# A change to a kernel

A Trainium2 kernel in raw Bass. Each change is traced through the code before it is run; then its result is given, and at the end why.

## The inputs

From the reference program:

~~~python
kernel_name = 'mk_decoder_postln_d1_seqx_r8_eb86b8'
~~~

The reference program's inputs, by name, type and shape:

~~~text
x: float32 [8, 128, 512]
ctx_4096: float32 [8, 128, 512]
mask_1x1xSxS2_ff0: float32 [1, 1, 128, 128]
L0_attn_w_in: float32 [1284, 512]
L0_attn_conv_w: float32 [768, 4]
L0_attn_conv_b: float32 [768]
L0_attn_A_log: float32 [4]
L0_attn_D: float32 [4]
L0_attn_dt_bias: float32 [4]
L0_attn_w_out: float32 [512, 512]
L0_attn_ln1_w: float32 [512]
L0_attn_ln2_w: float32 [512]
L0_attn_gate_w: float32 [1792, 512]
L0_attn_up_w: float32 [1792, 512]
L0_attn_down_w: float32 [512, 1792]
L0_xattn_Wq: float32 [4096, 512]
L0_xattn_Wk: float32 [1024, 512]
L0_xattn_Wv: float32 [1024, 512]
L0_xattn_Wo: float32 [512, 4096]
L0_xattn_q_norm_w: float32 [128]
L0_xattn_k_norm_w: float32 [128]
L0_ffn_router_w: float32 [4, 512]
L0_ffn_A: float32 [4, 16, 512]
L0_ffn_B: float32 [4, 512, 16]
~~~

## The kernel

This version passes the check below. Parts that the changes do not touch are left out, as marked.

~~~python
from contextlib import ExitStack
import concourse.bass as bass
from concourse import mybir
B, L, DM = 8, 128, 512
P = 128
KT = DM // P
HALF = 4
NTOK = HALF * L
NH, DSTATE, DCONV = 4, 128, 4
NCONV = 6
NPIECE = NCONV + NH
INTER = 1792
MLP_IT = INTER // (2 * P)
GROUPS, GH, HD = 8, 4, 128
NE, RANK = 4, 16
EPS = 1e-5
LORA_SCALE = 4.0
ATANH_TERMS = 8
def build_program(nc, x, ctx_t, mask, consts, chan, rows, w_dt, w_in, w_out, w_gu, w_dn,
                  w_q, w_kv, w_o, w_ra, w_b, out):
    fp32 = mybir.dt.float32
    f32r = mybir.dt.float32r
    bf16 = mybir.dt.bfloat16
    ALU = mybir.AluOpType
    ACT = mybir.ActivationFunctionType
    X = mybir.AxisListType.X
    ctx = ExitStack()
    with ctx:
        def sb(where, name, shape, dt=fp32):
            return where.enter_context(nc.sbuf_tensor(name, shape, dt))
        def sem(name):
            return ctx.enter_context(nc.semaphore(name))
        def f32(ap):
            return ap.bitcast(fp32)
        act_hi = sb(ctx, "act_hi", [P, KT, B * L], f32r)
        act_lo = sb(ctx, "act_lo", [P, KT, B * L], f32r)
        res = sb(ctx, "res", [P, B, DM])
# ... lines 38 to 107 left out
            bl_sb = sb(m, "bl_sb", [NE * RANK, DM])
            cmp_m = sb(m, "cmp_m", [P, 2, NE, NE])
            lg = sb(m, "lg", [P, B, NE])
            c1 = sb(m, "c1", [P, B, NE, NE])
            c2 = sb(m, "c2", [P, B, NE, NE])
            rank_t = sb(m, "rank_t", [P, B, NE])
            lmax = sb(m, "lmax", [P, B])
            ge = sb(m, "ge", [P, B, NE])
            gsum = sb(m, "gsum", [P, B])
            mid = sb(m, "mid", [P, B, NE, RANK])
            midt = sb(m, "midt", [NE * RANK, B, P])
        bank = [ctx.enter_context(nc.psum_tensor(f"bank{i}", [P, 512], fp32)) for i in range(8)]
# ... lines 120 to 165 left out
        s_mm, s_done, max_done, p_exp, p_rec, p_norm = (sem("s_mm"), sem("s_done"), sem("max_done"),
                                                        sem("p_exp"), sem("p_rec"), sem("p_norm"))
        pt_mm, pthi_done, ptlo_done = sem("pt_mm"), sem("pthi_done"), sem("ptlo_done")
        pv_mm, othi_done, otlo_done = sem("pv_mm"), sem("othi_done"), sem("otlo_done")
        d_mm, d_add = sem("d_mm"), sem("d_add")
        f_x2t, ra_mm, lg_done, f_exp, mid_done = (sem("f_x2t"), sem("ra_mm"), sem("lg_done"),
                                                  sem("f_exp"), sem("mid_done"))
        mt_mm, mt_ev, dl_mm, dl_add = sem("mt_mm"), sem("mt_ev"), sem("dl_mm"), sem("dl_add")
        block = ctx.enter_context(nc.Block())
        OUT_COL = 0
        DN_COL, GU_COL = 2048, 3072
        WKV_COL = 0
        WQ_COL = [1024, 1536, 3072, 3584]
        OUT_BANK = [6, 6, 6, 6, 6, 7, 6, 7]
        WQ_SLOT = [1, 3, 4, 5]
        WO_COL = [2048, 2560, 4096, 4608]
        RAC = NE + NE * RANK
        def mamba_raw(p):
            return raw_b[:, (p - 4) * 512:(p - 3) * 512] if 4 <= p < 8 else raw_a[:, p % 8 * 512:(p % 8 + 1) * 512]
        @block.sync
        def _(sp_eng):
            def load_x(b):
                sp_eng.dma_start(res[:, b, :], x[b]).then_inc(ld_x[b], 16)
            def load_win(p):
                if p >= 8:
                    sp_eng.wait_ge(win_l, p - 7)
                sp_eng.dma_start(mamba_raw(p), w_in[p]).then_inc(ld_win[p % 8], 16)
# ... lines 193 to 217 left out
            def load_ctx(i):
                if i >= 2:
                    sp_eng.wait_ge(cx_l, i - 1)
                sp_eng.dma_start(raw_b[:, 1024 + i % 2 * 512:1536 + i % 2 * 512],
                                 ctx_t[i // 2, :, i % 2 * 512:(i % 2 + 1) * 512]).then_inc(ld_ctx[i % 2], 16)
            load_ctx(0)
            load_ctx(1)
            def load_xre(n):
                sp_eng.dma_start(xre[:, n * HALF:(n + 1) * HALF, :],
                                 x[n * HALF:(n + 1) * HALF].rearrange("b l d -> l b d")).then_inc(ld_xre[n], 16)
            def next_mlp(c):
                sp_eng.wait_ge(dn_l, 2 * c + 2)
                sp_eng.dma_start(raw_b[:, 0:1024], w_dn[bass.ds(c + 1, 1)].rearrange("a p n -> (a p) n"))\
                    .then_inc(ld_dn, 16)
                sp_eng.wait_ge(gu_l, 4 * c + 4)
                sp_eng.dma_start(raw_a[:, :], w_gu[bass.ds(c + 1, 1)].rearrange("a p n -> (a p) n"))\
                    .then_inc(ld_gu, 16)
# ... lines 235 to 256 left out
            sp_eng.dma_start(ra_sb[:, :, :], w_ra).then_inc(ld_lora[0], 16)
            sp_eng.dma_start(bl_sb[:, :], w_b).then_inc(ld_lora[1], 16)
            def next_group(g):
                sp_eng.wait_ge(wq_l, 4 * g + 4)
# ... lines 261 to 270 left out
            for b in range(B):
                sp_eng.wait_ge(n_x, 33 + b)
                sp_eng.dma_start(out[b], res[:, b, :]).then_inc(st_out, 16)
            sp_eng.wait_ge(st_out, 16 * B)
        @block.tensor
        def _(pe):
            mm = nc.tensor.matmul
            def mm3(o, l_hi, l_lo, r_hi, r_lo, first, last):
                mm(o, l_hi, r_hi, start=first, stop=False)
                mm(o, l_hi, r_lo, start=False, stop=False)
                return mm(o, l_lo, r_hi, start=False, stop=last)
            def norm_t(i, banks):
                pe.wait_ge(n_x, i + 1)
                if i >= 2:
                    pe.wait_ge(n_lo, i - 1)
                for k in range(KT):
                    t = nc.tensor.transpose(banks[i % 2][:, k * P:(k + 1) * P],
                                            xn[:, i % 2, k * P:(k + 1) * P], ident)
                t.then_inc(n_t, 1)
# ... lines 290 to 316 left out
            def dt_turn(n):
                pe.wait_ge(dt_ev, n + 1)
                for j in range(HALF):
                    t = nc.tensor.transpose(bank[6][:, j * NH:(j + 1) * NH], dt_row[:, j * L:(j + 1) * L],
                                            ident[0:NH, 0:NH])
                t.then_inc(dt_t, 1)
            def ssm1(b):
# ... lines 324 to 329 left out
                if b:
                    pe.wait_ge(exp_done, b)
                mm(bank[2][:, :], strict, md[:, b % 2, :, :], start=True, stop=True).then_inc(cum_mm, 1)
                if b >= 2:
                    pe.wait_ge(att_done, b - 1)
                mm(bank[3 + b % 2][:, :], xbc[:, n, 1, tok], xbc[:, n, 2:6, tok], start=True, stop=True).then_inc(sc_mm, 1)
            def ssm2(b):
                pe.wait_ge(att_done, b + 1)
                pe.wait_ge(xt_ev, b + 1)
                if b:
                    pe.wait_ge(y1_done, b)
                mm(bank[5][:, :], xtok[:, b % 2, :], att[:, :, :], start=True, stop=True).then_inc(y_mm, 1)
            def out_step(b):
                pe.wait_ge(wout_l, 4)
# ... lines 344 to 346 left out
                elif b:
                    pe.wait_ge(o_add, b if b < 6 else b - 1)
                for k in range(NH):
                    c0 = OUT_COL + k * 512
# ... lines 351 to 492 left out
            def ss_step(g, n, h):
                i = 8 * g + 4 * n + h
                pe.wait_ge(qsq_done, i + 1)
                if not (isinstance(g, int) and i == 0):
                    pe.wait_ge(qv_done, i)
                for j in range(HALF):
                    t = mm(bank[7][:, j:j + 1], qsq[:, j * L:(j + 1) * L], ones[:, :], start=True, stop=True)
                t.then_inc(ss_mm, 1)
            def kt_step(g, n):
                pe.wait_ge(kn_done, 2 * g + n + 1)
                wait_bank(g, 5 * n + 4)
                for j in range(HALF):
                    t = nc.tensor.transpose(bank[(5 * n + 4) % 2][:, j * P:(j + 1) * P], kraw[:, j, :], ident)
                t.then_inc(kt_mm, 1)
            def s_step(g, jj):
                n, j = jj // HALF, jj % HALF
                t_i = 8 * g + jj
                pe.wait_ge(q_ev, 8 * g + 4 * n + 4)
                pe.wait_ge(kt_ev, 2 * g + n + 1)
                if not (isinstance(g, int) and t_i == 0):
                    pe.wait_ge(s_done, t_i)
                tok = slice(j * L, (j + 1) * L)
                for h in range(GH):
                    t = mm(bank[3][:, h * L:(h + 1) * L], q_t[:, n, h, tok], k_t[:, n, tok],
                           start=True, stop=True)
                t.then_inc(s_mm, 1)
            def pt_step(g, jj):
                t_i = 8 * g + jj
                pe.wait_ge(p_norm, t_i + 1)
                if not (isinstance(g, int) and t_i == 0):
                    pe.wait_ge(ptlo_done, t_i)
                for h in range(GH):
                    t = nc.tensor.transpose(bank[4][:, h * L:(h + 1) * L], pb[:, jj % 2, h, :], ident)
                t.then_inc(pt_mm, 1)
            def pv_step(g, jj):
                t_i = 8 * g + jj
                pe.wait_ge(ptlo_done, t_i + 1)
                if not (isinstance(g, int) and t_i == 0):
                    pe.wait_ge(otlo_done, t_i)
                n, j = jj // HALF, jj % HALF
                mm3(bank[5][:, :], v_hi[:, n, j, :], v_lo[:, n, j, :], pt_hi[:, :], pt_lo[:, :], True, True)\
                    .then_inc(pv_mm, 1)
            def d_step(g, jj):
                t_i = 8 * g + jj
                pe.wait_ge(otlo_done, t_i + 1)
                if not (isinstance(g, int) and t_i == 0):
                    pe.wait_ge(d_add, t_i)
                for h in range(GH):
                    hs = slice(h * L, (h + 1) * L)
                    c0 = WO_COL[h]
                    if jj == 0:
                        pe.wait_ge(wo_l, 4 * g + h + 1)
                    t = mm3(bank[6][:, :], ot_hi[:, hs], ot_lo[:, hs], w_hi[:, c0:c0 + 512],
                            w_lo[:, c0:c0 + 512], h == 0, h == GH - 1)
                t.then_inc(d_mm, 1)
            def slot(g, jj, produce, before=True):
                n, j = jj // HALF, jj % HALF
                pg, pn = (g, 1) if n == 0 else (g + 1, 0)
                if produce:
                    if j == 0:
                        kv_step(pg, pn, 0)
                    q_step((pg, pn), j)
                    if j == 3:
                        kt_step(pg, pn)
                if j < 3:
                    s_step(g, jj + 1)
                if produce and j < 3:
                    kv_step(pg, pn, j + 1)
                pt_step(g, jj)
                if before:
                    d_step(*((g, jj - 1) if jj else (g - 1, 7)))
                if produce:
                    ss_step(pg, pn, j)
                pv_step(g, jj)
                if j == 3 and produce:
                    s_step(pg, 4 * pn)
# ... lines 569 to 582 left out
            with pe.Fori(0, GROUPS - 1) as g:
                for jj in range(1, 8):
                    slot(g, jj, True)
                slot(g + 1, 0, True)
            def lora_in(b):
                if b == 0:
                    pe.wait_ge(ld_lora[0], 16)
                pe.wait_ge(f_x2t, b + 1)
                o = bank[(2, 7)[b // 4]]
                for k in range(KT):
                    t = mm(o[:, b % 4 * RAC:(b % 4 + 1) * RAC], x2t[:, b % 2, k, :], ra_sb[:, k, :],
                           start=(k == 0), stop=(k == KT - 1))
                t.then_inc(ra_mm, 1)
            def f_norm_t(i):
                pe.wait_ge(n_x, i + 1)
                if i >= 26:
                    pe.wait_ge(f_x2t, i - 25)
                for k in range(KT):
                    t = nc.tensor.transpose(tb[i % 2][:, k * P:(k + 1) * P], res[:, i - 24, k * P:(k + 1) * P],
                                            ident)
                t.then_inc(n_t, 1)
            def mt_step(i):
                pe.wait_ge(mid_done, i + 1)
                for b in range(4 * i, 4 * i + 4):
                    t = nc.tensor.transpose(bank[(2, 7)[i]][0:NE * RANK, b % 4 * P:(b % 4 + 1) * P],
                                            mid[:, b, :, :].rearrange("p e r -> p (e r)"), ident)
                t.then_inc(mt_mm, 1)
            def dl_step(b):
                if b == 0:
                    pe.wait_ge(ld_lora[1], 16)
                    pe.wait_ge(s_done, 64)
                    pe.wait_ge(d_add, 64)
                pe.wait_ge(mt_ev, b // 4 + 1)
                if b >= 2:
                    pe.wait_ge(dl_add, b - 1)
                mm(bank[(3, 6)[b % 2]][:, :], midt[:, b, :], bl_sb[:, :], start=True, stop=True)\
                    .then_inc(dl_mm, 1)
            last = GROUPS - 1
            for jj in range(1, 4):
                slot(last, jj, True)
            pe.wait_ge(kt_ev, 16)
            pe.wait_ge(qv_done, 64)
            slot(last, 4, False)
            f_norm_t(24)
            f_norm_t(25)
            slot(last, 5, False)
            lora_in(0)
            f_norm_t(26)
            lora_in(1)
            f_norm_t(27)
            slot(last, 6, False)
            lora_in(2)
            f_norm_t(28)
            lora_in(3)
            slot(last, 7, False)
            f_norm_t(29)
            lora_in(4)
            d_step(last, 7)
            mt_step(0)
            f_norm_t(30)
            lora_in(5)
            lora_in(6)
            f_norm_t(31)
            lora_in(7)
            for b in range(4):
                dl_step(b)
            mt_step(1)
            for b in range(4, 8):
                dl_step(b)
        @block.scalar
        def _(act):
            A = nc.scalar.activation
            def square(i):
                if i < 8:
                    act.wait_ge(ld_x[i], 16)
                else:
                    act.wait_ge(o_add, i - 7)
                if i >= 1:
                    act.wait_ge(n_ssq, i)
                A(junk[:, :], res[:, i % 8, :], ACT.Square, accum_out=stat[:, i:i + 1]).then_inc(n_ssq, 1)
            def norm_hi(i, banks):
                act.wait_ge(n_t, i + 1)
                b = i % 8
                A(act_hi[:, :, b * L:(b + 1) * L], banks[i % 2][:, :].rearrange("p (k n) -> p k n", k=KT),
                  ACT.Copy).then_inc(n_hi, 1)
            def win_hi(p):
                act.wait_ge(ld_win[p % 8], 16 * (p // 8 + 1))
                A(w_hi[:, p * 512:(p + 1) * 512], mamba_raw(p), ACT.Copy).then_inc(win_h, 1)
# ... lines 671 to 708 left out
            def conv_tanh(q):
                act.wait_ge(conv_c, q + 1)
                if q >= 2:
                    act.wait_ge(conv_out, q - 1)
                A(th[:, 1 + q % 2, :], cbuf[:, q % 3, :], ACT.Tanh).then_inc(conv_th, 1)
            def dt_evac(n):
                act.wait_ge(dt_mm, n + 1)
                if n:
                    act.wait_ge(dt_t, n)
                A(dt_row[:, :], bank[6][0:NH, :], ACT.Copy).then_inc(dt_ev, 1)
            def dt_exp(n):
                act.wait_ge(dt_a, n + 1)
                A(sp[:, 2, :], sp[:, 1, :], ACT.Exp).then_inc(dt_exp_done, 1)
            def x_evac(b):
                act.wait_ge(xt_mm, b + 1)
                if b >= 2:
                    act.wait_ge(y_mm, b - 1)
                A(xtok[:, b % 2, :], bank[7][:, 0:P], ACT.Copy).then_inc(xt_ev, 1)
# ... lines 727 to 735 left out
            def y_split(b):
                act.wait_ge(y1_done, b + 1)
                if b >= 4:
                    act.wait_ge(o_mm, b - 3)
                A(y_hi[:, b % 4, :, :], yb[:, b % 2, :, :], ACT.Copy).then_inc(yhi_done, 1)
# ... lines 741 to 796 left out
            def wout_hi(k):
                if k == 0:
                    act.wait_ge(ld_wout, 16)
                    act.wait_ge(in_mm, 14)
                A(w_hi[:, OUT_COL + k * 512:OUT_COL + (k + 1) * 512], raw_b[:, k * 512:(k + 1) * 512],
                  ACT.Copy).then_inc(wout_h, 1)
# ... lines 803 to 825 left out
            def dn_hi(c, i):
                act.wait_ge(ld_dn, 16 * c + 16)
                if not (isinstance(c, int) and c == 0):
                    act.wait_ge(o_mm, 8 + 8 * c)
                A(w_hi[:, DN_COL + i * 512:DN_COL + (i + 1) * 512], raw_b[:, i * 512:(i + 1) * 512],
                  ACT.Copy).then_inc(dn_h, 1)
# ... lines 832 to 851 left out
            def silu(c, m_i):
                act.wait_ge(gu_mm, 4 * c + m_i + 1)
                if not (isinstance(c, int) and 4 * c + m_i < 2):
                    act.wait_ge(h_done, 4 * c + m_i - 1)
                A(sg[:, m_i % 2, :], bank[(2, 4)[m_i % 2]][:, :], ACT.Silu).then_inc(silu_done, 1)
            def h_split(c, m_i):
                act.wait_ge(h_done, 4 * c + m_i + 1)
                if not (isinstance(c, int) and c == 0):
                    act.wait_ge(o_mm, 8 + 8 * c - 4 + 4 * (m_i // 2))
                k, n = m_i % 2, m_i // 2
                A(h_hi[:, k, n * NTOK:(n + 1) * NTOK], hb[:, m_i % 2, :], ACT.Copy).then_inc(hhi_done, 1)
            def ctx_split(i):
                act.wait_ge(ld_ctx[i % 2], 16 * (i // 2 + 1))
                if i == 0:
                    act.wait_ge(o_mm, 8)
                    act.wait_ge(n_x, 16)
                A(ctx_hi[:, i // 2, i % 2 * 512:(i % 2 + 1) * 512],
                  raw_b[:, 1024 + i % 2 * 512:1536 + i % 2 * 512], ACT.Copy).then_inc(cx_h, 1)
# ... lines 870 to 901 left out
            def wq_hi(g, h):
                act.wait_ge(ld_q, 16 * g + 16)
                if isinstance(g, int) and g == 0:
                    act.wait_ge(*((o_mm, 8) if h < 2 else (gu_mm, 4 * MLP_IT)))
                else:
                    act.wait_ge(q_mm, 8 * g - 4 + h + 1)
                A(w_hi[:, WQ_COL[h]:WQ_COL[h] + 512], raw_a[:, h * 512:(h + 1) * 512],
                  ACT.Copy).then_inc(wq_h, 1)
# ... lines 910 to 942 left out
            def kt_evac(g, n):
# ... lines 944 to 949 left out
                A(k_t[:, n, :], bank[(5 * n + 4) % 2][:, :], ACT.Copy, scale=qk_w[:, 0:1]).then_inc(kt_ev, 1)
            def softmax_exp(g, jj):
                t_i = 8 * g + jj
                act.wait_ge(max_done, t_i + 1)
                for h in range(GH):
                    t = A(pb[:, jj % 2, h, :], pb[:, jj % 2, h, :], ACT.Exp, bias=nmax[:, jj % 2, h:h + 1],
                          accum_out=psum_[:, jj % 2, h:h + 1])
                t.then_inc(p_exp, 1)
            def pt_evac(g, jj):
                act.wait_ge(pt_mm, 8 * g + jj + 1)
                if not (isinstance(g, int) and 8 * g + jj == 0):
                    act.wait_ge(pv_mm, 8 * g + jj)
                A(pt_hi[:, :], bank[4][:, :], ACT.Copy).then_inc(pthi_done, 1)
            def ot_evac(g, jj):
                act.wait_ge(pv_mm, 8 * g + jj + 1)
                if not (isinstance(g, int) and 8 * g + jj == 0):
                    act.wait_ge(d_mm, 8 * g + jj)
                A(ot_hi[:, :], bank[5][:, :], ACT.Copy).then_inc(othi_done, 1)
            def slot(g, jj, produce, refill=True):
                n, j = jj // HALF, jj % HALF
                pg, pn = (g, 1) if n == 0 else (g + 1, 0)
                if produce and j == 0:
                    kv_evac(pg, pn, 0)
                if j == 0:
                    softmax_exp(g, jj)
                if produce:
                    q_evac(pg, pn, j)
                    if j == 3:
                        kt_evac(pg, pn)
                if produce and j < 3:
                    kv_evac(pg, pn, j + 1)
                pt_evac(g, jj)
                if j < 3:
                    softmax_exp(g, jj + 1)
                if refill and jj in WQ_SLOT:
                    wq_hi(g + 1, WQ_SLOT.index(jj))
                if jj == 0 and not (isinstance(g, int) and g == 0):
                    for h in range(GH):
                        wo_hi(g, h)
                if refill and jj == 2:
                    wkv_hi(g + 1, 0)
                    wkv_hi(g + 1, 1)
                ot_evac(g, jj)
            def res_copy(i):
                act.wait_ge(n_x, i + 1)
                A(res[:, i - 16, :], xn[:, i % 2, :], ACT.Copy).then_inc(res_x, 1)
            for i in range(16, 20):
                res_copy(i)
# ... lines 998 to 1010 left out
            with act.Fori(0, GROUPS - 1) as g:
                for jj in range(1, 8):
                    slot(g, jj, True)
                slot(g + 1, 0, True, refill=False)
            def x2_evac(b):
                act.wait_ge(n_t, 25 + b)
                if b >= 2:
                    act.wait_ge(ra_mm, b - 1)
                A(x2t[:, b % 2, :, :], tb[b % 2][:, :].rearrange("p (k n) -> p k n", k=KT), ACT.Copy)\
                    .then_inc(f_x2t, 1)
            def gate_exp(i):
                act.wait_ge(lg_done, i + 1)
                A(ge[:, 4 * i:4 * i + 4, :], ge[:, 4 * i:4 * i + 4, :], ACT.Exp).then_inc(f_exp, 1)
            def mt_evac(i):
                act.wait_ge(mt_mm, i + 1)
                A(midt[:, 4 * i:4 * i + 4, :], bank[(2, 7)[i]][0:NE * RANK, :].rearrange("p (b n) -> p b n", b=4),
                  ACT.Copy).then_inc(mt_ev, 1)
            last = GROUPS - 1
            for jj in range(1, 4):
                slot(last, jj, True, refill=False)
            slot(last, 4, False, refill=False)
            x2_evac(0)
            x2_evac(1)
            slot(last, 5, False, refill=False)
            x2_evac(2)
            x2_evac(3)
            slot(last, 6, False, refill=False)
            x2_evac(4)
            slot(last, 7, False, refill=False)
            x2_evac(5)
            gate_exp(0)
            mt_evac(0)
            x2_evac(6)
            x2_evac(7)
            gate_exp(1)
            mt_evac(1)
        @block.gpsimd
        def _(pool):
            TT = nc.gpsimd.tensor_tensor
            def lo(dst, src, hi, done):
                TT(dst, src, f32(hi), ALU.subtract).then_inc(done, 1)
            def rsqrt(i):
                pool.wait_ge(n_var, i + 1)
                TT(rstd[:, i:i + 1], var[:, i:i + 1], pow_m[:, 0:1], ALU.pow).then_inc(n_rstd, 1)
            def win_rest(p):
                pool.wait_ge(win_h, p + 1)
                s = slice(p * 512, (p + 1) * 512)
                lo(w_lo[:, s], mamba_raw(p), w_hi[:, s], win_l)
            pool.wait_ge(setup_v, 2)
            nq = NCONV * DCONV + NCONV
            for i in range(4):
                rsqrt(i)
                if i == 1:
                    win_rest(0)
# ... lines 1065 to 1067 left out
            TT(diag_d[:, :, :], d2[:, :].unsqueeze(2).to_broadcast([P, NH, L]),
               ident.unsqueeze(1).to_broadcast([P, NH, L]), ALU.mult).then_inc(diag_done, 1)
            TT(qk_w[:, :], chan_sb[:, nq:nq + 1], chan_sb[:, nq + 1:nq + 2], ALU.mult).then_inc(setup_p, 1)
            for p in range(2, 6):
                win_rest(p)
            def decay_in(b):
# ... lines 1074 to 1079 left out
                TT(md[:, b % 2, :, :], dt_sb[:, b * NH:(b + 1) * NH].unsqueeze(2).to_broadcast([P, NH, L]),
                   tri_half.unsqueeze(1).to_broadcast([P, NH, L]), ALU.mult).then_inc(md_done, 1)
            def decay_out(b):
                pool.wait_ge(exp_done, b + 1)
                TT(em[:, b % 2, :, :], em[:, b % 2, :, :], md[:, b % 2, :, :], ALU.mult).then_inc(em_done, 1)
            def y_rest(b):
                pool.wait_ge(yhi_done, b + 1)
                lo(y_lo[:, b % 4, :, :], yb[:, b % 2, :, :], y_hi[:, b % 4, :, :], ylo_done)
# ... lines 1088 to 1092 left out
            def wout_rest(k):
                pool.wait_ge(wout_h, k + 1)
                s = slice(OUT_COL + k * 512, OUT_COL + (k + 1) * 512)
                lo(w_lo[:, s], raw_b[:, k * 512:(k + 1) * 512], w_hi[:, s], wout_l)
# ... lines 1097 to 1112 left out
            def gu_rest(c, i):
                pool.wait_ge(gu_h, 4 * c + i + 1)
                s = slice(GU_COL + i * 512, GU_COL + (i + 1) * 512)
                lo(w_lo[:, s], raw_a[:, i * 512:(i + 1) * 512], w_hi[:, s], gu_l)
            def dn_rest(c, i):
                pool.wait_ge(dn_h, 2 * c + i + 1)
                s = slice(DN_COL + i * 512, DN_COL + (i + 1) * 512)
                lo(w_lo[:, s], raw_b[:, i * 512:(i + 1) * 512], w_hi[:, s], dn_l)
# ... lines 1121 to 1139 left out
            def add_x(b):
                pool.wait_ge(ld_xre[b // HALF], 16)
                pool.wait_ge(n_x, 9 + b)
                TT(res[:, b, :], res[:, b, :], xre[:, b, :], ALU.add).then_inc(x_add, 1)
            def mlp_step(c):
                first, last = (isinstance(c, int) and c == x for x in (0, MLP_IT - 1))
# ... lines 1146 to 1164 left out
            def wkv_rest(g, i):
                pool.wait_ge(wkv_h, 2 * g + i + 1)
                s = slice(WKV_COL + i * 512, WKV_COL + (i + 1) * 512)
                lo(w_lo[:, s], raw_b[:, i * 512:(i + 1) * 512], w_hi[:, s], wkv_l)
            def wq_rest(g, h):
                pool.wait_ge(wq_h, 4 * g + h + 1)
                s = slice(WQ_COL[h], WQ_COL[h] + 512)
                lo(w_lo[:, s], raw_a[:, h * 512:(h + 1) * 512], w_hi[:, s], wq_l)
            def wo_rest(g, h):
                pool.wait_ge(wo_h, 4 * g + h + 1)
                s = slice(WO_COL[h], WO_COL[h] + 512)
                lo(w_lo[:, s], raw_b[:, h * 512:(h + 1) * 512], w_hi[:, s], wo_l)
# ... lines 1177 to 1180 left out
            def q_rsqrt(g, n, h):
                i = 8 * g + 4 * n + h
                pool.wait_ge(qv_done, i + 1)
                if not (isinstance(g, int) and 8 * g + 4 * n < 8):
                    pool.wait_ge(s_done, 8 * g + 4 * n - 3)
                TT(qr[:, 4 * n + h, :], qv[:, 4 * n + h, :], pow_m[:, 0:HALF], ALU.pow).then_inc(qr_done, 1)
            def k_rsqrt(g, n):
                pool.wait_ge(kvar_done, 2 * g + n + 1)
                if not (isinstance(g, int) and 2 * g + n == 0):
                    pool.wait_ge(kn_done, 2 * g + n)
                TT(kv[:, 2, :], kv[:, 1, :], pow_m[:, 0:HALF], ALU.pow).then_inc(kr_done, 1)
            def p_scale(g, jj):
                pool.wait_ge(p_rec, 8 * g + jj + 1)
                TT(pb[:, jj % 2, :, :], pb[:, jj % 2, :, :],
                   prec[:, jj % 2, :].unsqueeze(2).to_broadcast([P, GH, L]), ALU.mult).then_inc(p_norm, 1)
            def slot(g, jj, produce, refill=True):
                n, j = jj // HALF, jj % HALF
                pg, pn = (g, 1) if n == 0 else (g + 1, 0)
                if j == 0:
                    p_scale(g, jj)
                if produce and j == 2:
                    k_rsqrt(pg, pn)
                if j < 3:
                    p_scale(g, jj + 1)
                if produce:
                    q_rsqrt(pg, pn, j)
                if refill and jj in WQ_SLOT:
                    wq_rest(g + 1, WQ_SLOT.index(jj))
                if jj == 0 and not (isinstance(g, int) and g == 0):
                    for h in range(GH):
                        wo_rest(g, h)
                if refill and jj == 2:
                    wkv_rest(g + 1, 0)
                    wkv_rest(g + 1, 1)
            for i in range(16, 24):
                rsqrt(i)
                if i in (19, 20):
                    wq_rest(0, i - 17)
            k_rsqrt(0, 0)
            for h in range(GH):
                q_rsqrt(0, 0, h)
            for h in range(GH):
                wo_rest(0, h)
            slot(0, 0, True)
            with pool.Fori(0, GROUPS - 1) as g:
                for jj in range(1, 8):
                    slot(g, jj, True)
                slot(g + 1, 0, True, refill=False)
            for jj in range(1, 8):
                slot(GROUPS - 1, jj, jj < 4, refill=False)
                rsqrt(23 + jj)
            for i in range(31, 40):
                rsqrt(i)
        @block.vector
        def _(dve):
            V = nc.vector
            TT, STT, TS = V.tensor_tensor, V.scalar_tensor_tensor, V.tensor_scalar
            count = [0]
            def link(ins):
                count[0] += 1
                ins.then_inc(vch, 1)
                dve.wait_ge(vch, count[0])
            def lo(dst, src, hi, done):
                TT(dst, src, f32(hi), ALU.subtract).then_inc(done, 1)
            def rms_var(i):
                dve.wait_ge(n_ssq, i + 1)
                TS(var[:, i:i + 1], stat[:, i:i + 1], 1.0 / DM, EPS, ALU.mult, ALU.add).then_inc(n_var, 1)
            def rms_x(i):
                dve.wait_ge(n_rstd, i + 1)
# ... lines 1250 to 1255 left out
            def norm_lo(i, banks):
                dve.wait_ge(n_hi, i + 1)
                b = i % 8
                lo(act_lo[:, :, b * L:(b + 1) * L], banks[i % 2][:, :].rearrange("p (k n) -> p k n", k=KT),
                   act_hi[:, :, b * L:(b + 1) * L], n_lo)
# ... lines 1261 to 1302 left out
            def conv_silu(q):
                dve.wait_ge(conv_th, q + 1)
                STT(xbc[:, q // NCONV, q % NCONV, :], th[:, 1 + q % 2, :], 1.0, cbuf[:, q % 3, :],
                    ALU.add, ALU.mult).then_inc(conv_out, 1)
            def z_silu(i):
                n, h = i // NH, i % NH
                f = NPIECE * n + NCONV + h
                dve.wait_ge(z_th, i + 1)
                STT(zt[:, h, n * NTOK:(n + 1) * NTOK], th[:, 0, :], 1.0, bank[f % 2][:, :], ALU.add, ALU.mult)\
                    .then_inc(z_out, 1)
# ... lines 1313 to 1333 left out
            def att_mul(b):
# ... lines 1335 to 1340 left out
                link(TT(att[:, :, :], em[:, b % 2, :, :], bank[3 + b % 2][:, :].rearrange("p (h n) -> p h n", h=NH),
                        ALU.mult))
                TT(att[:, :, :], att[:, :, :], diag_d[:, :, :], ALU.add).then_inc(att_done, 1)
            def y_out(b):
                dve.wait_ge(y_mm, b + 1)
                if b >= 2:
                    dve.wait_ge(ylo_done, b - 1)
                dve.wait_ge(z_out, NH * (b // HALF) + NH)
                TT(yb[:, b % 2, :, :], zt[:, :, b * L:(b + 1) * L],
                   bank[5][:, :].rearrange("p (h n) -> p h n", h=NH), ALU.mult).then_inc(y1_done, 1)
            def add_res(i, b, o):
                dve.wait_ge(o_mm, i + 1)
                TT(res[:, b, :], res[:, b, :], bank[o][:, :], ALU.add).then_inc(o_add, 1)
            tb = (bank[0], bank[1])
            conv(0)
# ... lines 1356 to 1441 left out
            rms_x(14)
            def ln_stats(i):
                b = i % 8
                if i >= 18:
                    dve.wait_ge(n_mv, i - 17)
                V.bn_stats(bst[:, i % 2, :], res[:, b, :]).then_inc(n_bn, 1)
                dve.wait_ge(n_bn, i - 15)
                V.bn_aggr(mv[:, i, :], bst[:, i % 2, :]).then_inc(n_mv, 1)
                dve.wait_ge(n_mv, i - 15)
                TS(var[:, i:i + 1], mv[:, i, 1:2], EPS, None, ALU.add).then_inc(n_var, 1)
            def ln_x(i):
                b = i % 8
                dve.wait_ge(n_rstd, i + 1)
                dve.wait_ge(n_t, i - 1)
                TS(xn[:, i % 2, :], res[:, b, :], mv[:, i, 0:1], rstd[:, i:i + 1], ALU.subtract, ALU.mult)\
                    .then_inc(n_x, 1)
            def ctx_rest(i):
                dve.wait_ge(cx_h, i + 1)
                cs = slice(i % 2 * 512, (i % 2 + 1) * 512)
                lo(ctx_lo[:, i // 2, cs], raw_b[:, 1024 + i % 2 * 512:1536 + i % 2 * 512],
                   ctx_hi[:, i // 2, cs], cx_l)
            def v_rest(g, n, j):
                i = 8 * g + 4 * n + j
                dve.wait_ge(vhi_done, i + 1)
                lo(v_lo[:, n, j, :], bank[2][:, HD:2 * HD], v_hi[:, n, j, :], vlo_done)
                if j == 0 and not (isinstance(g, int) and 2 * g + n == 0):
                    dve.wait_ge(kt_mm, 2 * g + n)
                V.tensor_copy(kraw[:, j, :], bank[2][:, 0:HD]).then_inc(kraw_done, 1)
# ... lines 1470 to 1504 left out
            def k_var(g, n):
                u = 2 * g + n
                dve.wait_ge(ksq_done, 8 * g + 4 * n + 4)
                if not (isinstance(g, int) and u == 0):
                    dve.wait_ge(kr_done, 2 * g + n)
                TS(kv[:, 1, :], kv[:, 0, :], 1.0 / HD, EPS, ALU.mult, ALU.add).then_inc(kvar_done, 1)
            def k_norm(g, n):
                dve.wait_ge(kr_done, 2 * g + n + 1)
                dve.wait_ge(kraw_done, 8 * g + 4 * n + 4)
                TT(kraw[:, :, :], kraw[:, :, :], kv[:, 2, :].unsqueeze(2).to_broadcast([P, HALF, HD]), ALU.mult)\
                    .then_inc(kn_done, 1)
            def q_var(g, n, h):
                i = 8 * g + 4 * n + h
                dve.wait_ge(ss_mm, i + 1)
                if not (isinstance(g, int) and 8 * g + 4 * n < 8):
                    dve.wait_ge(qr_done, 8 * g + 4 * n - 3)
                TS(qv[:, 4 * n + h, :], bank[7][:, 0:HALF], HD * EPS, None, ALU.add).then_inc(qv_done, 1)
            def softmax_max(g, jj):
                n, j = jj // HALF, jj % HALF
                t_i = 8 * g + jj
                dve.wait_ge(s_mm, t_i + 1)
                dve.wait_ge(qr_done, 8 * g + 4 * n + 4)
                if not (isinstance(g, int) and t_i < 2):
                    dve.wait_ge(pt_mm, t_i - 1)
                for h in range(GH):
                    t = STT(pb[:, jj % 2, h, :], bank[3][:, h * L:(h + 1) * L], qr[:, 4 * n + h, j:j + 1],
                            mask_sb[:, :], ALU.mult, ALU.add)
                t.then_inc(s_done, 1)
                dve.wait_ge(s_done, t_i + 1)
                V.tensor_reduce(nmax[:, jj % 2, :], pb[:, jj % 2, :, :], X, ALU.max, negate=True)\
                    .then_inc(max_done, 1)
            def softmax_rec(g, jj):
                dve.wait_ge(p_exp, 8 * g + jj + 1)
                V.reciprocal(prec[:, jj % 2, :], psum_[:, jj % 2, :]).then_inc(p_rec, 1)
            def pt_rest(g, jj):
                dve.wait_ge(pthi_done, 8 * g + jj + 1)
                lo(pt_lo[:, :], bank[4][:, :], pt_hi[:, :], ptlo_done)
            def ot_rest(g, jj):
                dve.wait_ge(othi_done, 8 * g + jj + 1)
                lo(ot_lo[:, :], bank[5][:, :], ot_hi[:, :], otlo_done)
            def add_out(g, jj):
                t_i = 8 * g + jj
                dve.wait_ge(d_mm, t_i + 1)
                TT(res[:, jj, :], res[:, jj, :], bank[6][:, :], ALU.add).then_inc(d_add, 1)
            def slot(g, jj, produce, before=True):
                n, j = jj // HALF, jj % HALF
                pg, pn = (g, 1) if n == 0 else (g + 1, 0)
                if j == 0:
                    if produce:
                        v_rest(pg, pn, 0)
                    softmax_rec(g, jj)
                if j < 3:
                    softmax_max(g, jj + 1)
                    if produce:
                        v_rest(pg, pn, j + 1)
                if produce and j == 2:
                    k_var(pg, pn)
                pt_rest(g, jj)
                if j < 3:
                    softmax_rec(g, jj + 1)
                if produce and j == 2:
                    k_norm(pg, pn)
                if before:
                    add_out(*((g, jj - 1) if jj else (g - 1, 7)))
                if produce:
                    q_var(pg, pn, j)
                ot_rest(g, jj)
                if j == 3 and produce:
                    softmax_max(pg, 4 * pn)
# ... lines 1574 to 1581 left out
            q_var(0, 0, 3)
            dve.wait_ge(res_x, 8)
            dve.wait_ge(ld_small[4], 16)
            softmax_max(0, 0)
            slot(0, 0, True, before=False)
            with dve.Fori(0, GROUPS - 1) as g:
                for jj in range(1, 8):
                    slot(g, jj, True)
                slot(g + 1, 0, True)
            def ln2(i):
                b = i % 8
                dve.wait_ge(n_rstd, i + 1)
                TS(res[:, b, :], res[:, b, :], mv[:, i, 0:1], rstd[:, i:i + 1], ALU.subtract, ALU.mult).then_inc(n_x, 1)
            def gates_rank(i):
                tl = slice(4 * i, 4 * i + 4)
                ps = bank[(2, 7)[i]][:, 0:4 * RAC].rearrange("p (b c) -> p b c", b=4)
                dve.wait_ge(ra_mm, 4 * i + 4)
                link(V.tensor_copy(lg[:, tl, :], ps[:, :, 0:NE]))
                for b in range(4):
                    o = lg[:, 4 * i + b, :]
                    own = o.unsqueeze(2).to_broadcast([P, NE, NE])
                    other = o.unsqueeze(1).to_broadcast([P, NE, NE])
                    TT(c1[:, 4 * i + b, :, :], other, own, ALU.is_ge)
                    t = TT(c2[:, 4 * i + b, :, :], other, own, ALU.is_gt)
                link(t)
                for b in range(4):
                    TT(c1[:, 4 * i + b, :, :], c1[:, 4 * i + b, :, :], cmp_m[:, 0, :, :], ALU.mult)
                    t = TT(c2[:, 4 * i + b, :, :], c2[:, 4 * i + b, :, :], cmp_m[:, 1, :, :], ALU.mult)
                link(t)
                link(TT(c1[:, tl, :, :].rearrange("p b e f -> p (b e f)"), c1[:, tl, :, :].rearrange("p b e f -> p (b e f)"),
                        c2[:, tl, :, :].rearrange("p b e f -> p (b e f)"), ALU.add))
                V.tensor_reduce(rank_t[:, tl, :].rearrange("p b e -> p (b e)"),
                                c1[:, tl, :, :].rearrange("p b e f -> p (b e) f"), X, ALU.add)
                link(V.tensor_reduce(lmax[:, tl], lg[:, tl, :], X, ALU.max))
                TT(ge[:, tl, :], lg[:, tl, :], lmax[:, tl].unsqueeze(2).to_broadcast([P, 4, NE]), ALU.subtract)\
                    .then_inc(lg_done, 1)
            def gates_mid(i):
                tl = slice(4 * i, 4 * i + 4)
                ps = bank[(2, 7)[i]][:, 0:4 * RAC].rearrange("p (b c) -> p b c", b=4)
                dve.wait_ge(f_exp, i + 1)
                fl = ge[:, tl, :].rearrange("p b e -> p (b e)")
                link(STT(fl, rank_t[:, tl, :].rearrange("p b e -> p (b e)"), 1.5, fl, ALU.is_lt, ALU.mult))
                link(V.tensor_reduce(gsum[:, tl], ge[:, tl, :], X, ALU.add))
                link(V.reciprocal(gsum[:, tl], gsum[:, tl]))
                link(TS(gsum[:, tl], gsum[:, tl], LORA_SCALE, None, ALU.mult))
                link(TT(ge[:, tl, :], ge[:, tl, :], gsum[:, tl].unsqueeze(2).to_broadcast([P, 4, NE]), ALU.mult))
                for b in range(4):
                    t = TT(mid[:, 4 * i + b, :, :], ps[:, b, NE:].rearrange("p (e r) -> p e r", e=NE),
                           ge[:, 4 * i + b, :].unsqueeze(2).to_broadcast([P, NE, RANK]), ALU.mult)
                t.then_inc(mid_done, 1)
            def add_delta(b):
                dve.wait_ge(dl_mm, b + 1)
                TT(res[:, b, :], res[:, b, :], bank[(3, 6)[b % 2]][:, :], ALU.add).then_inc(dl_add, 1)
                dve.wait_ge(dl_add, b + 1)
            for e in range(NE):
                V.memset(cmp_m[:, 0, e, :], 0.0)
                t = V.memset(cmp_m[:, 1, e, :], 0.0)
            link(t)
            for e in range(NE):
                if e:
                    t = V.memset(cmp_m[:, 0, e, 0:e], 1.0)
                if e < NE - 1:
                    t = V.memset(cmp_m[:, 1, e, e + 1:NE], 1.0)
            link(t)
            last = GROUPS - 1
            for jj in range(1, 8):
                slot(last, jj, jj < 4)
                b = jj - 1
                dve.wait_ge(d_add, 8 * last + b + 1)
                ln_stats(24 + b)
                if b:
                    ln2(23 + b)
            add_out(last, 7)
            dve.wait_ge(d_add, 64)
            ln_stats(31)
            ln2(30)
            gates_rank(0)
            ln2(31)
            gates_mid(0)
            gates_rank(1)
            for b in range(B):
                if b == 0:
                    add_delta(0)
                    ln_stats(32)
                    gates_mid(1)
                else:
                    add_delta(b)
                    ln_stats(32 + b)
                    ln2(31 + b)
            ln2(39)
_OUT = ((B, L, DM), "float32")
def kernel(x, ctx_4096, mask_1x1xSxS2_ff0, L0_attn_w_in, L0_attn_conv_w, L0_attn_conv_b, L0_attn_A_log,
           L0_attn_D, L0_attn_dt_bias, L0_attn_w_out, L0_attn_ln1_w, L0_attn_ln2_w, L0_attn_gate_w,
           L0_attn_up_w, L0_attn_down_w, L0_xattn_Wq, L0_xattn_Wk, L0_xattn_Wv, L0_xattn_Wo,
           L0_xattn_q_norm_w, L0_xattn_k_norm_w, L0_ffn_router_w, L0_ffn_A, L0_ffn_B):
    import numpy as np
    import concourse.bacc as bacc
    from concourse.bass_utils import run_bass_kernel_spmd
    a = np.asarray
    def pieces(w, cols):
        n = w.shape[0] // cols
        return a(w).reshape(n, cols, KT, P).transpose(0, 3, 2, 1).reshape(n, P, KT * cols)
    w_in = a(L0_attn_w_in)
    cut = [0, 512, 1280, 1284]
    z, xbc, dt = (w_in[cut[i]:cut[i + 1]] for i in range(3))
    gate, up = pieces(L0_attn_gate_w, P), pieces(L0_attn_up_w, P)
    w_gu = np.stack([gate.reshape(MLP_IT, 2, P, 512), up.reshape(MLP_IT, 2, P, 512)], 2)
    w_q = pieces(L0_xattn_Wq, P).reshape(GROUPS, GH, P, 512).transpose(0, 2, 1, 3).reshape(GROUPS, P, 2048)
    wk, wv = (a(w).reshape(GROUPS, HD, KT, P).transpose(0, 3, 2, 1) for w in (L0_xattn_Wk, L0_xattn_Wv))
    w_o = a(L0_xattn_Wo).T.reshape(GROUPS, GH, HD, DM).transpose(0, 2, 1, 3).reshape(GROUPS, P, 2048)
    idx = np.arange(P)
    tri = (idx[:, None] <= idx[None, :]).astype(np.float32) * np.float32(0.5)
    strict = (idx[:, None] > idx[None, :]).astype(np.float32)
    arrays = {
        "x": a(x),
        "ctx_t": a(ctx_4096).reshape(B * L, KT, P).transpose(1, 2, 0),
        "mask": a(mask_1x1xSxS2_ff0).reshape(L, L),
        "consts": np.concatenate([np.eye(P, dtype=np.float32), tri, strict], 1),
        "chan": np.concatenate([a(L0_attn_conv_w).reshape(NCONV, P, DCONV).transpose(1, 0, 2).reshape(P, -1),
                                a(L0_attn_conv_b).reshape(NCONV, P).T,
                                a(L0_xattn_q_norm_w)[:, None], a(L0_xattn_k_norm_w)[:, None]], 1),
        "rows": np.concatenate([a(L0_attn_ln1_w), a(L0_attn_ln2_w), a(L0_attn_A_log), a(L0_attn_D),
                                a(L0_attn_dt_bias)]),
        "w_dt": dt.reshape(NH, KT, P).transpose(2, 1, 0).reshape(P, KT * NH),
        "w_in": pieces(np.concatenate([xbc, z], 0), P),
        "w_out": a(L0_attn_w_out).T.reshape(NH, P, DM).transpose(1, 0, 2).reshape(P, NH * DM),
        "w_gu": w_gu.transpose(0, 3, 1, 2, 4).reshape(MLP_IT, P, 2048),
        "w_dn": a(L0_attn_down_w).T.reshape(MLP_IT, 2, P, DM).transpose(0, 2, 1, 3).reshape(MLP_IT, P, 1024),
        "w_q": w_q,
        "w_kv": np.concatenate([wk, wv], 3).reshape(GROUPS, P, 1024),
        "w_o": w_o,
        "w_ra": np.concatenate([a(L0_ffn_router_w), a(L0_ffn_A).reshape(NE * RANK, DM)], 0)
                  .reshape(NE + NE * RANK, KT, P).transpose(2, 1, 0),
        "w_b": a(L0_ffn_B).transpose(0, 2, 1).reshape(NE * RANK, DM),
    }
    arrays = {k: np.ascontiguousarray(v) for k, v in arrays.items()}
    nc = bacc.Bacc("TRN2", target_bir_lowering=False, num_devices=1)
    args = {k: nc.dram_tensor(f"in_{k}", v.shape, mybir.dt.from_np(v.dtype), kind="ExternalInput").ap()
            for k, v in arrays.items()}
    o = nc.dram_tensor("out_0", _OUT[0], mybir.dt.float32, kind="ExternalOutput").ap()
    build_program(nc, **args, out=o)
    r = run_bass_kernel_spmd(nc, [{f"in_{k}": v for k, v in arrays.items()}], core_ids=[0])
    return r.results[0]["out_0"]
~~~

## The check

Each version is built for the chip and then run in the instruction-level simulator with its race detector on. The run must end, and the outputs must be finite and agree with the reference within bounds. A version can fail by a data race, a semaphore race, a deadlock, NaN or inf, wrong values, a read of memory that it has not written, or a refusal by the build. The simulator fills memory that was never written with NaN and refuses most reads of bytes that still belong to an earlier tile.

## Change 1, to the kernel above

~~~diff
--- before.py
+++ after.py
@@ -610,42 +610,41 @@
             def dl_step(b):
                 if b == 0:
                     pe.wait_ge(ld_lora[1], 16)
-                    pe.wait_ge(s_done, 64)
-                    pe.wait_ge(d_add, 64)
+                    pe.wait_ge(s_done, 8 * GROUPS)
+                    pe.wait_ge(ptlo_done, 8 * GROUPS)
                 pe.wait_ge(mt_ev, b // 4 + 1)
                 if b >= 2:
                     pe.wait_ge(dl_add, b - 1)
-                mm(bank[(3, 6)[b % 2]][:, :], midt[:, b, :], bl_sb[:, :], start=True, stop=True)\
+                mm(bank[3 + b % 2][:, :], midt[:, b, :], bl_sb[:, :], start=True, stop=True)\
                     .then_inc(dl_mm, 1)
+            def last_slot(jj, fill):
+                if jj < 7:
+                    s_step(last, jj + 1)
+                d_step(last, jj - 1)
+                pt_step(last, jj)
+                for step, b in fill:
+                    step(b)
+                pv_step(last, jj)
             last = GROUPS - 1
             for jj in range(1, 4):
                 slot(last, jj, True)
             pe.wait_ge(kt_ev, 16)
             pe.wait_ge(qv_done, 64)
-            slot(last, 4, False)
-            f_norm_t(24)
-            f_norm_t(25)
-            slot(last, 5, False)
-            lora_in(0)
-            f_norm_t(26)
-            lora_in(1)
-            f_norm_t(27)
-            slot(last, 6, False)
-            lora_in(2)
-            f_norm_t(28)
-            lora_in(3)
-            slot(last, 7, False)
-            f_norm_t(29)
-            lora_in(4)
+            last_slot(4, ((f_norm_t, 24), (f_norm_t, 25)))
+            last_slot(5, ((lora_in, 0), (f_norm_t, 26), (lora_in, 1), (f_norm_t, 27)))
+            last_slot(6, ((lora_in, 2), (lora_in, 3), (f_norm_t, 28)))
+            last_slot(7, ((lora_in, 4), (f_norm_t, 29)))
+            lora_in(5)
+            f_norm_t(30)
+            mt_step(0)
+            dl_step(0)
             d_step(last, 7)
-            mt_step(0)
-            f_norm_t(30)
-            lora_in(5)
             lora_in(6)
+            dl_step(1)
             f_norm_t(31)
             lora_in(7)
-            for b in range(4):
-                dl_step(b)
+            dl_step(2)
+            dl_step(3)
             mt_step(1)
             for b in range(4, 8):
                 dl_step(b)
@@ -1028,19 +1027,22 @@
             last = GROUPS - 1
             for jj in range(1, 4):
                 slot(last, jj, True, refill=False)
-            slot(last, 4, False, refill=False)
-            x2_evac(0)
-            x2_evac(1)
-            slot(last, 5, False, refill=False)
-            x2_evac(2)
-            x2_evac(3)
-            slot(last, 6, False, refill=False)
-            x2_evac(4)
-            slot(last, 7, False, refill=False)
-            x2_evac(5)
+            def last_slot(jj, tiles):
+                if jj == 4:
+                    softmax_exp(last, 4)
+                if jj < 7:
+                    softmax_exp(last, jj + 1)
+                pt_evac(last, jj)
+                for b in tiles:
+                    x2_evac(b)
+                ot_evac(last, jj)
+            last_slot(4, (0, 1))
+            last_slot(5, (2, 3))
+            last_slot(6, (4,))
+            last_slot(7, (5,))
             gate_exp(0)
+            x2_evac(6)
             mt_evac(0)
-            x2_evac(6)
             x2_evac(7)
             gate_exp(1)
             mt_evac(1)
@@ -1226,8 +1228,15 @@
                 for jj in range(1, 8):
                     slot(g, jj, True)
                 slot(g + 1, 0, True, refill=False)
-            for jj in range(1, 8):
-                slot(GROUPS - 1, jj, jj < 4, refill=False)
+            last = GROUPS - 1
+            for jj in range(1, 4):
+                slot(last, jj, True, refill=False)
+                rsqrt(23 + jj)
+            for jj in range(4, 8):
+                if jj == 4:
+                    p_scale(last, 4)
+                if jj < 7:
+                    p_scale(last, jj + 1)
                 rsqrt(23 + jj)
             for i in range(31, 40):
                 rsqrt(i)
@@ -1597,17 +1606,14 @@
                 ps = bank[(2, 7)[i]][:, 0:4 * RAC].rearrange("p (b c) -> p b c", b=4)
                 dve.wait_ge(ra_mm, 4 * i + 4)
                 link(V.tensor_copy(lg[:, tl, :], ps[:, :, 0:NE]))
-                for b in range(4):
-                    o = lg[:, 4 * i + b, :]
-                    own = o.unsqueeze(2).to_broadcast([P, NE, NE])
-                    other = o.unsqueeze(1).to_broadcast([P, NE, NE])
-                    TT(c1[:, 4 * i + b, :, :], other, own, ALU.is_ge)
-                    t = TT(c2[:, 4 * i + b, :, :], other, own, ALU.is_gt)
-                link(t)
-                for b in range(4):
-                    TT(c1[:, 4 * i + b, :, :], c1[:, 4 * i + b, :, :], cmp_m[:, 0, :, :], ALU.mult)
-                    t = TT(c2[:, 4 * i + b, :, :], c2[:, 4 * i + b, :, :], cmp_m[:, 1, :, :], ALU.mult)
-                link(t)
+                own = lg[:, tl, :].unsqueeze(3).to_broadcast([P, 4, NE, NE])
+                other = lg[:, tl, :].unsqueeze(2).to_broadcast([P, 4, NE, NE])
+                TT(c1[:, tl, :, :], other, own, ALU.is_ge)
+                link(TT(c2[:, tl, :, :], other, own, ALU.is_gt))
+                TT(c1[:, tl, :, :], c1[:, tl, :, :], cmp_m[:, 0, :, :].unsqueeze(1).to_broadcast([P, 4, NE, NE]),
+                   ALU.mult)
+                link(TT(c2[:, tl, :, :], c2[:, tl, :, :],
+                        cmp_m[:, 1, :, :].unsqueeze(1).to_broadcast([P, 4, NE, NE]), ALU.mult))
                 link(TT(c1[:, tl, :, :].rearrange("p b e f -> p (b e f)"), c1[:, tl, :, :].rearrange("p b e f -> p (b e f)"),
                         c2[:, tl, :, :].rearrange("p b e f -> p (b e f)"), ALU.add))
                 V.tensor_reduce(rank_t[:, tl, :].rearrange("p b e -> p (b e)"),
@@ -1625,13 +1631,11 @@
                 link(V.reciprocal(gsum[:, tl], gsum[:, tl]))
                 link(TS(gsum[:, tl], gsum[:, tl], LORA_SCALE, None, ALU.mult))
                 link(TT(ge[:, tl, :], ge[:, tl, :], gsum[:, tl].unsqueeze(2).to_broadcast([P, 4, NE]), ALU.mult))
-                for b in range(4):
-                    t = TT(mid[:, 4 * i + b, :, :], ps[:, b, NE:].rearrange("p (e r) -> p e r", e=NE),
-                           ge[:, 4 * i + b, :].unsqueeze(2).to_broadcast([P, NE, RANK]), ALU.mult)
-                t.then_inc(mid_done, 1)
+                TT(mid[:, tl, :, :], ps[:, :, NE:].rearrange("p b (e r) -> p b e r", e=NE),
+                   ge[:, tl, :].unsqueeze(3).to_broadcast([P, 4, NE, RANK]), ALU.mult).then_inc(mid_done, 1)
             def add_delta(b):
                 dve.wait_ge(dl_mm, b + 1)
-                TT(res[:, b, :], res[:, b, :], bank[(3, 6)[b % 2]][:, :], ALU.add).then_inc(dl_add, 1)
+                TT(res[:, b, :], res[:, b, :], bank[3 + b % 2][:, :], ALU.add).then_inc(dl_add, 1)
                 dve.wait_ge(dl_add, b + 1)
             for e in range(NE):
                 V.memset(cmp_m[:, 0, e, :], 0.0)
@@ -1644,30 +1648,51 @@
                     t = V.memset(cmp_m[:, 1, e, e + 1:NE], 1.0)
             link(t)
             last = GROUPS - 1
-            for jj in range(1, 8):
-                slot(last, jj, jj < 4)
+            def last_slot(jj):
+                b = jj - 1
+                if jj < 7:
+                    softmax_max(last, jj + 1)
+                if jj == 4:
+                    softmax_rec(last, 4)
+                add_out(last, b)
+                pt_rest(last, jj)
+                if jj < 7:
+                    softmax_rec(last, jj + 1)
+                else:
+                    gates_rank(0)
+                dve.wait_ge(d_add, 8 * last + b + 1)
+                ln_stats(24 + b)
+                ot_rest(last, jj)
+                ln2(24 + b)
+            for jj in range(1, 4):
+                slot(last, jj, True)
                 b = jj - 1
                 dve.wait_ge(d_add, 8 * last + b + 1)
                 ln_stats(24 + b)
                 if b:
                     ln2(23 + b)
+            ln2(26)
+            for jj in range(4, 8):
+                last_slot(jj)
+            gates_mid(0)
             add_out(last, 7)
-            dve.wait_ge(d_add, 64)
+            dve.wait_ge(d_add, 8 * GROUPS)
             ln_stats(31)
-            ln2(30)
-            gates_rank(0)
+            add_delta(0)
             ln2(31)
-            gates_mid(0)
+            ln_stats(32)
+            add_delta(1)
+            ln_stats(33)
+            ln2(32)
             gates_rank(1)
-            for b in range(B):
-                if b == 0:
-                    add_delta(0)
-                    ln_stats(32)
-                    gates_mid(1)
-                else:
-                    add_delta(b)
-                    ln_stats(32 + b)
-                    ln2(31 + b)
+            add_delta(2)
+            ln_stats(34)
+            ln2(33)
+            gates_mid(1)
+            for b in range(3, B):
+                add_delta(b)
+                ln_stats(32 + b)
+                ln2(31 + b)
             ln2(39)
 _OUT = ((B, L, DM), "float32")
 def kernel(x, ctx_4096, mask_1x1xSxS2_ff0, L0_attn_w_in, L0_attn_conv_w, L0_attn_conv_b, L0_attn_A_log,
~~~

### Trace

1. Hunks, in order.
 - PE `dl_step`: drops `d_add >= 64`, adds `ptlo_done >= 64`, output banks (3, 6) become 3 and 4.
 - PE tail: new `last_slot` (order s, d, pt, fill, pv); `lora_in`, `f_norm_t`, `mt_step`, `dl_step` moved (banks 0, 1, 2, 3, 4, 6, 7).
 - ACT: new `last_slot`, with `x2_evac` between `pt_evac` and `ot_evac`; `x2_evac(6)` before `mt_evac(0)`.
 - Pool: slots 4..7 unrolled as `p_scale` and `rsqrt`.
 - DVE `gates_rank` and `gates_mid`: per-batch loops become one op with three free dims (lg, c1, c2, cmp_m, mid, ge, bank 2/7).
 - DVE `add_delta`: bank 3/4. DVE tail: new `last_slot`, reordered gates, deltas and norms.

2. Bank 3 in `dl_step(0)`. Its last reads are the STTs of `softmax_max(last, 7)`, whose last one carries `s_done`. 7*8+7+1 = 64 and `8 * GROUPS` = 64, so the kept wait covers it. Bank 4 in `dl_step(1)`: its readers are `pt_evac(7)` and `pt_rest(7)`. `pt_rest` waits `pthi_done` 64 and increments `ptlo_done` to 64, and that value is awaited in `dl_step(0)`. Was the removed `d_add` wait needed? It guarded bank 6, which deltas no longer write. Reuse: `dl_step(2)` waits `dl_add >= 1` before rewriting bank 3, `dl_step(3)` waits 2 before bank 4. `add_delta` reads the same parity.

3. PE slot 4. `s_step(5)` has t_i = 61 and waits `s_done` 61. `softmax_max(last, 4)` came from `slot(last, 3, True)` through `softmax_max(pg, 4 * pn)`, so it is met. `d_step(3)` waits `otlo_done` 60 and `d_add` 59, both from DVE slot 3. `pt_step(4)` waits `p_norm` 61: Pool `p_scale(4)` needs `p_rec` 61, DVE `softmax_rec(4)` needs `p_exp` 61, ACT `softmax_exp(last, 4)` needs `max_done` 61. No link of that chain returns to PE.

4. Could DVE's `softmax_max(5)`, now ahead of `softmax_rec(4)`, block? It waits `s_mm` 62 (issued before `pt_step(4)`), `qr_done` 64 (Pool slots 0..3) and `pt_mm` 60 (slot 3's transpose, which also frees `pb[:, 1]`). It does not block. `add_out(3)` waits `d_mm` 60, which PE issues before `pt_step(4)`. `pt_rest(4)` waits `pthi_done` 61; ACT reaches it after `softmax_exp(5)`, which waits `max_done` 62.

5. The fill ahead of `pv_step(4)`. `f_norm_t(24)` and `(25)` wait `n_x` 25 and 26, given by `ln2(24)` and `ln2(25)` in DVE trips jj = 2 and 3. `ln2(26)` waits `n_rstd` 27, from Pool's `rsqrt(26)` at jj = 3. ACT `x2_evac(0)` and `(1)` wait `n_t` 25 and 26, both from PE instructions ahead of `pv_step(4)`, so `ot_evac(4)` is reached; it then waits `pv_mm` 61 from `pv_step(4)`. DVE `ot_rest(4)`, then `ln2(27)`, waits `n_rstd` 28 from Pool after `p_scale(5)`; that needs `p_rec` 62, already issued ahead of `ln_stats(27)`.

6. PE slot 5. `lora_in(0)` waits `f_x2t` 1, `f_norm_t(26)` waits `n_x` 27 and `f_x2t` 1, `lora_in(1)` waits `f_x2t` 2, and `f_norm_t(27)` waits `n_x` 28 and `f_x2t` 2. `ln2(27)` depends on `pv_step(4)` only. ACT's `x2_evac(2)` waits `n_t` 27 and `ra_mm` 1, `x2_evac(3)` waits 28 and 2; both are supplied before `pv_step(5)`. Bank 2's K/V reads precede `kt_ev` 16: `k_norm` waits `kraw_done` 64, whose copy follows the `v_lo` subtract on DVE. Parts of `kt_evac` and `kv_step` are unseen, but PE waits `kt_ev` 16 before slot 4 either way.

7. Slots 6 and 7. Slot 6: `lora_in(2)` and `(3)` need `f_x2t` 3 and 4; `f_norm_t(28)` needs `n_x` 29 (end of DVE slot 5) and `f_x2t` 3; ACT `x2_evac(4)` needs `n_t` 29 and `ra_mm` 3. Slot 7: `lora_in(4)` needs `f_x2t` 5; it writes bank 7, free after `qv_done` 64. `f_norm_t(29)` needs `n_x` 30 from `ln2(29)`; `x2_evac(5)` needs `n_t` 30 and `ra_mm` 4. `gates_rank(0)` before `ot_rest(7)` needs `ra_mm` 4, given in PE slot 6, so it does not hold `pv_step(7)`, whose `ptlo_done` 64 came earlier.

8. After slot 7. `lora_in(5)` waits `f_x2t` 6. `f_norm_t(30)` waits `n_x` 31, `ln2(30)` at the end of DVE slot 7, with `rsqrt(30)` at Pool jj = 7. `gates_mid(0)` waits `f_exp` 1: ACT's `gate_exp(0)` follows `ot_evac(7)`. `mt_step(0)` then waits `mid_done` 1 and overwrites bank 2 after its last reader. `dl_step(0)` waits `mt_ev` 1; ACT first does `x2_evac(6)`, needing `n_t` 31 and `ra_mm` 5, both from PE instructions ahead of `mt_step(0)`. That order closes. `d_step(7)` waits `otlo_done` 64.

9. Possible cycle: PE's `f_norm_t(31)` waits `n_x` 32, and `ln2(31)` now sits behind `add_delta(0)`. That needs `dl_mm` 1, issued before `d_step(7)` on PE. No cycle. `lora_in(6)` waits `f_x2t` 7, `dl_step(1)` nothing pending. `x2_evac(7)` needs `n_t` 32 and `ra_mm` 6, so `lora_in(7)` gets `f_x2t` 8. `add_delta(1)` needs `dl_mm` 2. `gates_rank(1)` needs `ra_mm` 8, issued ahead of `dl_step(2)`. `dl_step(3)` needs `dl_add` 2. `mt_step(1)` needs `mid_done` 2, behind `add_delta(2)` with `dl_mm` 3; met. `add_delta(3)` needs `dl_mm` 4, then deltas 4..7 wait on `mt_ev` 2 and the preceding `dl_add`.

10. Norm counts: stats run 27..30, 31, 32, 33, 34, 35..39; Pool's `rsqrt` runs the same sequence. `ln2` runs 24..30, 31, 32, 33, then b = 3..7 gives 34..38, then 39. `n_x` therefore matches SP's `33 + b`. The `bst` parity and `n_mv` waits see an unchanged sequence.

11. `res` hazards. `add_delta(0)` rewrites `res[:, 0]` after `f_norm_t(24)`: the transposes precede `dl_step(0)` on PE, where matmuls complete in program order, and `dl_mm` 1 is awaited. For b = 7, `f_norm_t(31)` precedes `dl_step(7)`. In-place `ln2(24+b)` follows `ln_stats` through `n_var` and `n_rstd`.

12. Merged operands. `own` has steps (4, 1, 0) and `other` (4, 0, 1) over [4, 4, 4]; element [e, f] compares logit f against e as before. The mask broadcasts (0, 4, 1). `mid` reads PSUM with steps (68, 16, 1) and `ge` with (4, 1, 0). Are these legal? The Trainium skill's DVE operand page describes the tensor_tensor form as three 3-D patterns, and its SBUF page takes partitions separately from the element dims; three free dims fit. `mid` has one PSUM tensor input, SBUF output. `c1` then `c2` with only the last linked: `link` waits for the later op on a strict FIFO engine, before `c1` is read. The four-batch `mid_done` now belongs to the sole writer.

13. Scratch reuse. `exp(jj+1)` writes `psum_` of slot jj-1's parity after `max_done`, which follows `softmax_rec(jj-1)` on DVE and is gated by `pt_mm`. `prec` was read by `p_scale(jj-1)` before that `pt_mm`. The allocation of scope `m` is partly left out; `cmp_m` in it is already written before the last group, so the printed lines show no new overlay.

14. Weighing: no fault was found in order, banks, counts or shapes. The riskiest new access is `dl_step(1)` writing bank 4, closed by `pe.wait_ge(ptlo_done, 8 * GROUPS)`; next is the three-free-dim operand form. The forecast is a pass.

Verdict before the run: it passes the check (chance of passing: 88 in 100).

### Result

The version passed the check.

## Why change 1 passed

A near version deadlocked:

~~~text
DeadlockException: Deadlock detected!
simulate(): machine quiescent with 26 timeline(s) still parked — deadlock:
  core 0 I-177: parked on SemWait { wait: SyncWait { sync_type: semaphore, id: 139, ant_name: Some("n_x"), wait_mode: sem_ge_imm, wait_value: Some(33), wait_reg: None }, receive_overhead_ns: 0 }
  core 0 I-2630: parked on SemWait { wait: SyncWait { sync_type: semaphore, id: 225, ant_name: Some("ptlo_done"), wait_mode: sem_ge_imm, wait_value: Some(64), wait_reg: None }, receive_overhead_ns: 12 }
[cut]
~~~

From that version to this one:

~~~diff
--- before.py
+++ after.py
@@ -1040,6 +1040,6 @@
             last_slot(5, (2, 3))
             last_slot(6, (4,))
+            last_slot(7, (5,))
             gate_exp(0)
-            last_slot(7, (5,))
             x2_evac(6)
             mt_evac(0)
~~~

The version holds because ACT runs `last_slot(7, (5,))` before `gate_exp(0)`. `gate_exp(0)` waits `lg_done` 1, which only `gates_rank(0)` supplies. DVE's `last_slot(7)` places `gates_rank(0)` after `pt_rest(last, jj)`, and that waits `pthi_done` 64. The 64th increment comes from ACT's `pt_evac(last, 7)`, inside `last_slot(7, (5,))`. With that call first, ACT delivers 64, `pt_rest` raises `ptlo_done` to 64, `gates_rank(0)` runs (its `ra_mm` 4 was issued in PE slot 6), and `gate_exp(0)` can start.

The near version puts `gate_exp(0)` first. ACT then waits for DVE's `lg_done`, while DVE waits in `pt_rest` for `pthi_done` from an evacuation queued behind ACT's own wait. The message fits: I-2630, parked on `ptlo_done` 64, is likely the PE's `pv_step(last, 7)`, the first instruction there with that value. I-177, parked on `n_x` 33, is likely the SP wait before the first output store, a downstream victim. The ACT and DVE waits are cut from the message, so the pair is derived from the code. The deciding rule comes from the code: each queue takes its waits in order, so no wait may stand ahead of the instruction that its supplier needs.

The trace in hindsight. The forecast was right. Steps 7 and 8 decided it: `gates_rank(0)` needs only an already issued `ra_mm` 4 beyond `pt_rest(7)`, and "`gate_exp(0)` follows `ot_evac(7)`". They never name `lg_done`, the link that makes this order necessary.

Step 6 is false in "`ln2(27)` depends on `pv_step(4)` only": it also waits `n_rstd` 28, as step 5 says. Step 9 is false in "the preceding `dl_add`": `dl_step(b)` waits `dl_add` b - 1, given by `add_delta(b - 2)`. Step 14 credits bank 4's safety to the new `ptlo_done` wait, but `pv_step(last, 7)` already waits 64 earlier on PE. Step 13 is false in saying that `cmp_m` is written before the last group: DVE writes it after the loop, whose last trip already runs slot 0 of that group, so it is written before slots 1 to 7.

Steps 6 and 13 touch left-out lines. The pass settles step 12's operand form for the build and simulator; a chip was not run.

To carry over. When a tail is reordered across engines, take each wait moved ahead of a slot and follow its supplier back through that engine's queue, checking that it needs nothing from the waiting engine's own later instructions, as `lg_done` needs `pthi_done` 64 here.
